# A change to a kernel

A Trainium2 kernel in raw Bass. Each change is traced through the code before it is run; then its result is given, and at the end why.

## The inputs

From the reference program:

~~~python
kernel_name = 'mk_xattn_ffn_d1_seqx_r2_b9cb98'
~~~

The reference program's inputs, by name, type and shape:

~~~text
x: float32 [16, 512, 512]
ctx_1024: float32 [16, 120, 512]
L0_xattn_Wq: float32 [512, 512]
L0_xattn_Wk: float32 [512, 512]
L0_xattn_Wv: float32 [512, 512]
L0_xattn_Wo: float32 [512, 512]
L0_ffn_w_gate: float32 [1536, 512]
L0_ffn_w_up: float32 [1536, 512]
L0_ffn_w_down: float32 [512, 1536]
~~~

## The kernel

This version passes the check below. Parts that the changes do not touch are left out, as marked.

~~~python
import numpy as np
import concourse.bass as bass
from concourse import mybir
from contextlib import ExitStack
FP32 = mybir.dt.float32
FP16 = mybir.dt.float16
I16 = mybir.dt.int16
I32 = mybir.dt.int32
ALU = mybir.AluOpType
ACT = mybir.ActivationFunctionType
AX = mybir.AxisListType
B, S, D, NH, SK, F = 16, 512, 512, 16, 120, 1536
NO = F // 128
NU = 4 * B
NC = 3 * B
QMAX = 32767.0
# ... lines 17 to 19 left out
TOP = 16384.0
XS = 1024.0
WTOP = 2340.0
# ... lines 23 to 31 stand in the diff
    first = sum(n for t, n in KV_STEPS.items() if t < s)
    return range(first, first + KV_STEPS.get(s, 0))
def rotations():
# ... lines 35 to 59 left out
def build(nc, x, ctxt, wq, wk, wv, wo, w_gate, w_up, w_down, cosq, sinq, cosk, sink, eye, out, scr):
    x1_d, g_d, gq_d, up_d, xt_d, wt_d, sr_d = scr
    stack = ExitStack()
    with stack:
        def sem(name):
            return stack.enter_context(nc.semaphore(name))
        def sems(name, n):
            return [sem(f"{name}{i}") for i in range(n)]
        def sbuf(st, name, shape, dt=FP32):
            return st.enter_context(nc.sbuf_tensor(name, shape, dt))
        def sbufs(st, name, n, shape, dt=FP32):
            return [sbuf(st, f"{name}{i}", shape, dt) for i in range(n)]
        PB = stack.enter_context(nc.psum_tensor("banks", [128, 8, 512], FP32))
        bank = [PB[:, i, :] for i in range(8)]
        BQ_, BO_, BP_, BS_ = bank[4], bank[5], bank[6], bank[7]
        id32 = sbuf(stack, "id32", [128, 128])
# ... lines 76 to 78 left out
        gm = sbuf(stack, "gm", [128, 16])
        uns = sbuf(stack, "uns", [128, 32])
        mh = sbuf(stack, "mh", [128, 4])
        ones = sbuf(stack, "ones", [1, 128])
        amr = sbuf(stack, "amr", [1, 10])
        W0 = sbuf(stack, "W0", [128, 12288], FP16)
        XA = sbufs(stack, "XA", 2, [128, 4, 512])
# ... lines 86 to 93 left out
        s_am = sem("s_am")
        s_at = sem("s_at")
        s_ar = sem("s_ar")
        s_ab = sem("s_ab")
# ... lines 98 to 120 left out
        s_vu = sem("s_vu")
# ... lines 122 to 154 left out
        s_gt = sem("s_gt")
        s_gx = sem("s_gx")
        s_gb = sem("s_gb")
# ... lines 158 to 183 left out
        s_ev = sem("s_ev")
# ... lines 185 to 188 left out
        s_gqd = sems("s_gqd", 2)
        s_sq = sem("s_sq")
        s_gs = sem("s_gs")
# ... lines 192 to 197 stand in the diff
        s_al = sems("s_al2", 3)
        s_bl = sems("s_bl", 3)
        s_ls = sem("s_ls")
# ... lines 201 to 209 left out
        s_dmm = sem("s_dmm")
        s_dxr = sems("s_dxr", 2)
        s_dy = sem("s_dy")
# ... lines 213 to 219 stand in the diff
        RW = sbuf(st, "RW", [128, 2048])
        RX = sbuf(st, "RX", [128, 4, 512])
        WK = XC
# ... lines 223 to 230 left out
        amc = sbuf(st, "amc", [128, 9])
        cun = sbuf(st, "cun", [128, 4, 4])
        vmx = sbuf(st, "vmx", [128, 4])
        vun = sbuf(st, "vun", [128, 4])
        qsc = sbuf(st, "qsc", [128, 1])
        X, ST = XA[0], XA[1][:].rearrange("p j d -> p (j d)").bitcast(FP16).rearrange("p (a j d) -> p a j d", a=2, j=4)
        XT = [a[:].rearrange("p a j (k t) -> p a j k t", t=128) for a in XD]
        KR = [W0[:, 3840 * g:3840 * g + 3840].bitcast(FP32).rearrange("p (c n) -> p c n", c=4) for g in range(3)]
# ... lines 239 to 241 left out
        QR = sbufs(st, "QR", 8, [128, 512])
# ... lines 243 to 290 left out
        ct_banks = PB[:, 0:4, :].rearrange("p j (k t) -> p (j k) t", t=128)[:, :, 0:SK]
        def kv_empty(e, i):
            if i % 8 < 4:
                e.wait_ge(s_qe, ROT["k", i] + 1)
            else:
                e.wait_ge(s_ve, 4 * (i // 8) + i % 8 - 3)
# ... lines 297 to 312 left out
        def sp_x_load(e, b):
            if b:
                e.wait_ge(s_xlo, 2 * b)
            e.dma_start(X[:], x1_rows(b)).then_inc(s_x, 16)
# ... lines 317 to 324 left out
        def dma_recip(e, u):
# ... lines 326 to 331 left out
            to, sem_, _ = rb(u)
            e.dma_start(to, sr_d[1 + b % 2, 4 * c:4 * c + 4, :].unsqueeze(1).to_broadcast([4, 32, 512])).then_inc(sem_, 16)
# ... lines 334 to 343 left out
        def sp_attention(e):
            e.dma_start(id32[:], eye).then_inc(s_id, 16)
            sp_ctx_load(e, 0)
            e.dma_start(WLD[0], wk.rearrange("(k p) e -> p k e", p=128)).then_inc(s_wld[0], 16)
# ... lines 348 to 350 left out
            e.dma_start(WLD[1], wq.rearrange("(k p) e -> p k e", p=128)).then_inc(s_wld[1], 16)
            for a, t in ((cq, cosq), (sq, sinq)):
                e.dma_start(a[:], t).then_inc(s_tab, 16)
            e.dma_start(WLD[2], wv.rearrange("(k p) e -> p k e", p=128)).then_inc(s_wld[2], 16)
# ... lines 355 to 358 left out
            for s in range(NSTEP):
# ... lines 360 to 372 left out
                    dma_sums_in(e, b - 2)
                if s < NU:
                    sp_swap(e, ROT["q", s], 512)
# ... lines 376 to 389 stand in the diff
                    if u < NU - 4:
                        dma_recip(e, u)
                if c == 3 and 0 <= b - 2 < B - 1:
# ... lines 393 to 422 left out
        def pe_amax(e, n):
            if n == 0:
                e.wait_ge(s_id, 16)
            e.wait_ge(s_am, n + 1)
            e.transpose(PB[0:1, AMAX_BANK[n], 0:128], amc[:, n:n + 1], id32[:]).then_inc(s_at, 1)
        def pe_amax_all(e, n):
            if n == 0:
                e.wait_ge(s_const, NCONST)
            e.wait_ge(s_ar, n + 1)
            e.matmul(PB[:, AMAX_BANK[n], 128 + n:129 + n], ones[:], amr[0:1, n:n + 1], start=True, stop=True).then_inc(s_ab, 1)
        def pe_turn_ctx(e, g):
# ... lines 434 to 438 left out
            for j in range(4):
                for k in range(4):
                    t = e.transpose(PB[:, j, k * 128:k * 128 + SK], CX[0:SK, j, k * 128:(k + 1) * 128], id32[0:SK, 0:SK])
            t.then_inc(s_tp, 1)
        def pe_turn_x(e, h):
# ... lines 444 to 446 left out
            for j in range(2 * h, 2 * h + 2):
                for k in range(4):
                    t = e.transpose(PB[:, j, k * 128:(k + 1) * 128], X[:, j, k * 128:(k + 1) * 128], id32[:])
            t.then_inc(s_tp, 1)
        def pe_kv(e, i, s=-1):
            g, r = divmod(i, 8)
            pk = bank[kv_bank(i)]
            if i >= 2:
                kv_empty(e, i - 2)
# ... lines 456 to 477 left out
        def pe_scores(e, u):
# ... lines 479 to 489 left out
            for g in range(4):
                e.matmul(PB[0:SK, g, :], KR[g0][32 * g:32 * g + 32, c, bb * SK:(bb + 1) * SK], QR[u % 8][32 * g:32 * g + 32, :],
                         start=True, stop=False)
            for g in range(4):
                t = e.matmul(PB[0:SK, g, :], selM[32 * g:32 * g + 32, c, :], MT[32 * g:32 * g + 32, :], start=False, stop=True)
# ... lines 495 to 513 left out
        def pe_largest(e, u):
# ... lines 515 to 524 left out
            for j in range(4):
                for g in range(4):
                    t = e.matmul(PB[:, g, j * SK:(j + 1) * SK], QR[u % 8][32 * g:32 * g + 32, j * 128:(j + 1) * 128],
                                 KR[g0][32 * g:32 * g + 32, c, bb * SK:(bb + 1) * SK], start=True, stop=True)
            t.then_inc(s_sm, 1)
        def pe_turn_largest(e, b):
            e.wait_ge(s_qe, ROT["q", min(NU - 1, 4 * b + 6)] + 1)
            e.wait_ge(s_mx, 4 * b + 4)
            for j in range(4):
                t = e.transpose(BQ_[:, j * 128:(j + 1) * 128], MX[:, j, :, :].rearrange("p g r -> p (g r)"), id32[:])
            t.then_inc(s_mt, 1)
        def pe_output(e, u):
# ... lines 537 to 543 left out
            else:
                e.wait_ge(s_wlo, 4)
                e.wait_ge(s_vu, 3)
# ... lines 547 to 555 left out
        def pe_values(e, u):
            b, c = divmod(u, 4)
            e.wait_ge(s_p, u + 1)
# ... lines 559 to 567 stand in the diff
                h = 4 * c + g
                t = e.matmul(BP_[32 * g:32 * g + 32, :], V[0:SK, b, h * 32:h * 32 + 32], P[0:SK, g, :], start=True, stop=True)
            t.then_inc(s_pv, 1)
# ... lines 571 to 575 left out
        def pe_attention(e):
            pe_turn_ctx(e, 0)
            for n in (0, 1):
                pe_amax(e, n)
                pe_amax_all(e, n)
# ... lines 581 to 583 left out
            pe_amax(e, 2)
            pe_amax_all(e, 2)
            pe_turn_x(e, 1)
            pe_kv(e, 3)
# ... lines 588 to 594 stand in the diff
                    for j in range(4):
                        for k in range(4):
                            t = e.transpose(PB[:, j, k * 128:(k + 1) * 128], XA[0][:, j, k * 128:(k + 1) * 128], id32[:])
                    t.then_inc(s_tx, 1)
                if 0 <= s - 7 < NU:
# ... lines 600 to 612 stand in the diff
                    pe_amax(e, amax)
                for i in kv[:1]:
                    pe_kv(e, i, s)
                if 0 <= s - 2 < NU:
                    pe_largest(e, s - 2)
                if amax is not None:
                    pe_amax_all(e, amax)
# ... lines 620 to 628 left out
            e.wait_ge(s_g, 1)
            e.transpose(PB[0:1, 6, 0:128], gm[:, 14:15], id32[:]).then_inc(s_gt, 1)
            e.wait_ge(s_gx, 1)
            e.matmul(PB[:, 6, 128:129], ones[:], amr[0:1, 9:10], start=True, stop=True).then_inc(s_gb, 1)
# ... lines 633 to 637 left out
        def act_ctx(e, g):
            e.wait_ge(s_cu, 4 * g + 2)
            if g < 2:
                e.wait_ge(s_tp, (1, 4)[g])
                if g:
                    e.wait_ge(s_wlo, 3)
                e.activation(ct_part(g, 0), ct_banks, ACT.Copy, scale=cun[:, g, 1:2]).then_inc(s_chi, 1)
                return
            if g == 2:
                e.wait_ge(s_const, NCONST)
            else:
                e.wait_ge(s_ct, 16)
            e.activation(CS[0:SK, 0, :, :], CX[0:SK], ACT.Copy, scale=cun[0:SK, g, 1:2]).then_inc(s_chi, 1)
# ... lines 651 to 667 left out
        def act_normal(e, b):
            e.wait_ge(s_lnb, b + 1)
            for j in range(4):
                e.activation(X[:, j, :], X[:, j, :], ACT.Identity, bias=rs1[b % 2][:, 4 + j:5 + j],
                             scale=rs1[b % 2][:, j:j + 1]).then_inc(s_ln, 1)
        def act_x_high(e, b):
            if b == 0:
                for h in range(2):
                    e.wait_ge(s_tp, 2 + h)
                    e.activation(XD[0][:, 0, 2 * h:2 * h + 2, :], PB[:, 2 * h:2 * h + 2, :], ACT.Copy, scale=XS).then_inc(s_xhi, 1)
# ... lines 678 to 681 left out
            for h in range(2):
                e.activation(ST[:, 0, 2 * h:2 * h + 2, :], X[:, 2 * h:2 * h + 2, :], ACT.Copy, scale=XS).then_inc(s_xhi, 1)
        def act_attention(e):
            act_ctx(e, 0)
# ... lines 686 to 693 left out
            for s in range(NSTEP):
# ... lines 695 to 697 left out
                if 0 <= u < NU:
# ... lines 699 to 703 left out
                    e.activation(P[0:SK], PB[0:SK, 0:4, :], ACT.Exp, scale=SM_SCALE).then_inc(s_p, 1)
                if s < NU:
                    n = ROT["q", s]
                    e.wait_ge(s_q, s + 1)
                    if s == 0:
# ... lines 709 to 717 stand in the diff
                for u in normal_at(s):
                    nb, nc_ = divmod(u, 4)
                    e.wait_ge(s_an, u + 1)
# ... lines 721 to 726 left out
                if c == 2 and 0 <= b - 1 < B:
                    e.wait_ge(s_mt, b)
                    if b >= 2:
                        e.wait_ge(s_c1, 4 * (b - 2) + 4)
# ... lines 731 to 739 stand in the diff
                if s == 2 or c == 1 and 2 <= b + 1 < B:
                    act_x_high(e, b + 1)
                for k in range(12):
# ... lines 743 to 766 left out
        def dve_amax(e, n):
            e.wait_ge(s_at, n + 1)
            e.tensor_reduce(amr[0:1, n:n + 1], PB[0:1, AMAX_BANK[n], 0:128], AX.X, ALU.max).then_inc(s_ar, 1)
        def dve_ctx_max(e, g):
            e.wait_ge(s_cx, 16 * (g + 1))
            if g == 0:
                e.wait_ge(s_const, NCONST)
            n = AMAX.index(f"ctx{g}")
            e.tensor_reduce(amc[0:SK, n:n + 1], CX[0:SK], AX.XY, ALU.max, apply_absolute_value=True).then_inc(s_am, 1)
        def dve_ctx_unit(e, g):
            n = AMAX.index(f"ctx{g}")
            e.wait_ge(s_ab, n + 1)
            e.tensor_scalar(cun[:, g, 0:1], PB[:, AMAX_BANK[n], 128 + n:129 + n], 1.0 / TOP, 1e-30, ALU.mult, ALU.max).then_inc(s_cu, 1)
            e.wait_ge(s_cu, 4 * g + 1)
            e.reciprocal(cun[:, g, 1:2], cun[:, g, 0:1]).then_inc(s_cu, 1)
        def dve_ctx_low(e, g):
            e.wait_ge(s_chi, g + 1)
            e.wait_ge(s_cu, 4 * g + 2)
            if g < 2:
                e.scalar_tensor_tensor(ct_part(g, 1), ct_banks, cun[:, g, 1:2], ct_part(g, 0), ALU.mult, ALU.subtract).then_inc(s_clo, 1)
                return
            e.scalar_tensor_tensor(CS[0:SK, 1, :, :].rearrange("p j d -> p (j d)"), CX[0:SK].rearrange("p j d -> p (j d)"),
                                   cun[0:SK, g, 1:2], CS[0:SK, 0, :, :].rearrange("p j d -> p (j d)"),
                                   ALU.mult, ALU.subtract).then_inc(s_clo, 1)
# ... lines 791 to 797 left out
        def dve_w_max(e, m):
            n = AMAX.index(("wk", "wq", "wv", "wo")[m])
            e.wait_ge(s_wld[m], 16)
            e.tensor_reduce(amc[:, n:n + 1], WLD[m], AX.XY, ALU.max, apply_absolute_value=True).then_inc(s_am, 1)
        def dve_w_unit_of(e, m):
            n = AMAX.index(("wk", "wq", "wv", "wo")[m])
            e.wait_ge(s_ab, n + 1)
            e.tensor_scalar(wsc[:, m, 2:3], PB[:, AMAX_BANK[n], 128 + n:129 + n], 1.0 / TOP, 1e-30, ALU.mult, ALU.max).then_inc(s_wsc, 1)
            e.wait_ge(s_wsc, 2 * m + 1)
            e.reciprocal(wsc[:, m, 3:4], wsc[:, m, 2:3]).then_inc(s_wsc, 1)
        def dve_w_low(e, m):
            e.wait_ge(s_whi, m + 1)
            e.scalar_tensor_tensor(wpart[m][:, 1, :, :].rearrange("p k e -> p (k e)"), WLD[m].rearrange("p k e -> p (k e)"),
                                   wsc[:, m, 3:4], wpart[m][:, 0, :, :].rearrange("p k e -> p (k e)"),
                                   ALU.mult, ALU.subtract).then_inc(s_wlo, 1)
        def dve_rope_add(e, n):
            what, i = ROTS[n]
            e.wait_ge(s_rm2, n + 1)
            if what == "q":
                e.tensor_tensor(QR[i % 8][:], QR[i % 8][:], QW[n % 2][:], ALU.add).then_inc(s_radd, 1)
            else:
                g, r = divmod(i, 8)
                e.tensor_tensor(KR[g][:, r, :], KR[g][:, r, :], QW[n % 2][:, 0:4 * SK], ALU.add).then_inc(s_radd, 1)
        def dve_x_stats(e, b):
# ... lines 822 to 824 left out
            for j in range(4):
                e.bn_stats(st1[b % 2][:, j, :], X[:, j, :]).then_inc(s_lst, 1)
# ... lines 827 to 836 left out
        def dve_x_low(e, b):
            for h in range(2):
                e.wait_ge(s_xhi, 2 * b + h + 1)
                if b == 0:
                    e.scalar_tensor_tensor(XD[0][:, 1, 2 * h:2 * h + 2, :], PB[:, 2 * h:2 * h + 2, :], XS,
                                           XD[0][:, 0, 2 * h:2 * h + 2, :], ALU.mult, ALU.subtract).then_inc(s_xlo, 1)
                    continue
                e.scalar_tensor_tensor(ST[:, 1, 2 * h:2 * h + 2, :], X[:, 2 * h:2 * h + 2, :], XS, ST[:, 0, 2 * h:2 * h + 2, :],
# ... lines 845 to 850 left out
        def dve_v_max(e, g):
            e.wait_ge(s_ve, 4 * g + 4)
            e.tensor_reduce(vmx[0:SK, g:g + 1], V[0:SK, 4 * g:4 * g + 4, :], AX.XY, ALU.max, apply_absolute_value=True).then_inc(s_vmx, 1)
        def dve_w_scale(e, k, ld, s_, n, q):
# ... lines 855 to 857 left out
            e.tensor_reduce(q[:, 0:16], v3(ld), AX.X, ALU.max, apply_absolute_value=True).then_inc(s_wv1, 1)
# ... lines 859 to 861 left out
            e.tensor_reduce(q[:, 64:65], q[:, 16:32], AX.X, ALU.max).then_inc(s_wv2, 1)
            e.wait_ge(s_wv2, 6 * k + 2)
            e.tensor_scalar(uns[:, k:k + 1], q[:, 64:65], 1.0 / WTOP, None, ALU.mult).then_inc(s_wv2, 1)
            e.wait_ge(s_wv2, 6 * k + 3)
            e.reciprocal(q[:, 65:66], uns[:, k:k + 1]).then_inc(s_wv2, 1)
            e.wait_ge(s_wv2, 6 * k + 4)
            e.tensor_scalar(q[:, 48:64], q[:, 16:32], q[:, 65:66], None, ALU.mult).then_inc(s_wv2, 1)
            e.reciprocal(q[:, 32:48], q[:, 16:32]).then_inc(s_wv2, 1)
# ... lines 870 to 876 left out
        def dve_attention(e):
            e.wait_ge(s_id, 16)
            e.tensor_reduce(m4[:], id32[:].rearrange("p (g r) -> p r g", g=4)[:, 0:4, :], AX.X, ALU.max).then_inc(s_sel, 1)
            e.wait_ge(s_sel, 1)
            e.tensor_scalar(selM[:], m4[:].unsqueeze(2).to_broadcast([128, 4, SK]), -MS, None, ALU.mult).then_inc(s_sel, 1)
            dve_ctx_max(e, 0)
            dve_amax(e, 0)
            dve_ctx_unit(e, 0)
            dve_w_max(e, 0)
            dve_amax(e, 1)
            dve_w_unit_of(e, 0)
            dve_key_unit(e, 0)
            dve_ctx_low(e, 0)
            dve_w_low(e, 0)
            dve_x_stats(e, 0)
            dve_x_shift(e, 0)
            dve_w_max(e, 1)
            dve_amax(e, 2)
# ... lines 895 to 917 stand in the diff
                    e.wait_ge(s_o, u + 1)
                    e.wait_ge(s_xr[u % 2], 16 * (u // 2 + 1))
                    if u >= 2:
                        e.wait_ge(s_x1d[u % 2], 16 * (u // 2))
                        e.wait_ge(s_st2, 3 * (u - 2) + 3)
# ... lines 923 to 928 stand in the diff
                    dve_rope_add(e, ROT["q", s - 1])
                    for i in kv_at(s - 1):
                        if i % 8 < 4:
                            dve_rope_add(e, ROT["k", i])
                for u in normal_at(s):
                    if u >= NU - 4:
                        to, sem_, n = rb(u)
                        e.wait_ge(sem_, n)
                        e.wait_ge(s_a, u + 1)
                        e.tensor_tensor(A[:, u % 6, :], A[:, u % 6, :], to, ALU.mult).then_inc(s_an, 1)
                for u in output_at(s - 1):
                    ob, j = divmod(u, 4)
                    e.wait_ge(s_x1, u + 1)
                    if j == 0 and ob >= 2:
                        e.wait_ge(s_mv2, ob - 1)
                    e.bn_stats(st2[:, ob % 2, j, :], X1[u % 2]).then_inc(s_st2, 1)
                    e.tensor_reduce(xmx[:, u:u + 1], X1[u % 2], AX.X, ALU.max).then_inc(s_st2, 1)
# ... lines 946 to 953 stand in the diff
                    e.wait_ge(s_sm, u + 1)
                    if u == 0:
                        e.wait_ge(s_const, NCONST)
                    if mc == 0 and mb:
# ... lines 958 to 987 stand in the diff
                    if b == 2:
                        e.wait_ge(s_vu, 2)
                    e.reciprocal(RG[:], RG[:]).then_inc(s_rr, 1)
                    e.wait_ge(s_rr, 2 * (b - 2) + 1)
                    e.tensor_scalar(RG[:], RG[:], vun[:, 1:2], None, ALU.mult).then_inc(s_rr, 1)
# ... lines 993 to 1015 left out
            e.tensor_reduce(gm[:, 14:15], amx[:], AX.X, ALU.max).then_inc(s_g, 1)
            e.wait_ge(s_gt, 1)
            e.tensor_reduce(amr[0:1, 9:10], PB[0:1, 6, 0:128], AX.X, ALU.max).then_inc(s_gx, 1)
            e.wait_ge(s_gb, 1)
            e.tensor_scalar(gm[:, 0:1], PB[:, 6, 128:129], 1.0 / QMAX, 1e-12, ALU.mult, ALU.max).then_inc(s_g, 1)
            e.wait_ge(s_g, 2)
            e.reciprocal(gm[:, 1:2], gm[:, 0:1]).then_inc(s_g, 1)
            e.wait_ge(s_x1d[0], 16 * (NU // 2))
            e.wait_ge(s_x1d[1], 16 * (NU // 2))
            e.tensor_scalar(uns[:, 0:12], uns[:, 0:12], gm[:, 0:1], None, ALU.mult).then_inc(s_g, 1)
        def pool_rope_cosine(e, n):
            what, i = ROTS[n]
            if what == "q":
                v, to, cc = (lambda a: a[:]), QR[i % 8][:], cq[:]
            else:
                v = lambda a: a[:, 0:4 * SK].rearrange("p (b s) -> p b s", b=4)
                to = KR[i // 8][:, i % 8, :].rearrange("p (b s) -> p b s", b=4)
# ... lines 1033 to 1038 left out
            e.tensor_tensor(to, v(qe(n)), cc, ALU.mult).then_inc(s_rm1, 1)
# ... lines 1040 to 1055 left out
        def pool_attention(e):
            e.memset(amc[:], 0.0).then_inc(s_const, 1)
            e.memset(ones[:], 1.0).then_inc(s_const, 1)
            e.memset(mh[:], -0.5).then_inc(s_const, 1)
            e.memset(vmx[:], 0.0).then_inc(s_const, 1)
# ... lines 1061 to 1071 left out
            for s in range(NSTEP):
                b, c = divmod(s, 4)
                for u in normal_at(s):
                    if u < NU - 4:
                        to, sem_, n = rb(u)
                        e.wait_ge(sem_, n)
                        e.wait_ge(s_a, u + 1)
                        e.tensor_tensor(A[:, u % 6, :], A[:, u % 6, :], to, ALU.mult).then_inc(s_an, 1)
# ... lines 1080 to 1094 left out
                for ob in deviations_at(s):
                    q = rs2[:, 4 * ob:4 * ob + 4]
                    e.wait_ge(s_mv2, ob + 1)
                    e.tensor_scalar(q, mv2[:, 4 * ob:4 * ob + 4, 1], 1e-5, 1.0, ALU.add, ALU.mult).then_inc(s_rs2, 1)
                    e.wait_ge(s_rs2, 2 * ob + 1)
# ... lines 1100 to 1113 left out
        amf, arf = sbuf(stack, "amf", [128, 194]), sbuf(stack, "arf", [128, 194])
# ... lines 1115 to 1119 left out
        OB = sbufs(st, "OB", 3, [128, 4, 512])
        GL, GQ = sbufs(st, "GL", 2, [128, 2048]), sbufs(st, "GQ", 2, [128, 2048], I16)
        SG = sbuf(st, "SG", [128, 2048])
        SQ, GS = sbufs(st, "SQ", 2, [128, 2048], I32), sbufs(st, "GS", 2, [128, 2048])
        PR = sbuf(st, "PR", [128, 4, 512])
# ... lines 1125 to 1127 left out
        j_ld = [SG[:, 512 * i:512 * i + 512] for i in range(3)]
        PRf = PR[:].rearrange("p a t -> p (a t)")
# ... lines 1130 to 1167 left out
        def sp_gate(e):
            e.wait_ge(s_g, 4)
# ... lines 1170 to 1172 left out
            for i in range(B):
# ... lines 1174 to 1181 left out
                for m in range(3 * i, 3 * i + 3):
# ... lines 1183 to 1191 left out
                    e.wait_ge(s_ev, 4 * m + 4)
                    e.dma_start(chunk(g_d, m), flat(OB[m % 3][:])).then_inc(s_ob[m % 3], 16)
# ... lines 1194 to 1197 left out
        def pe_product(e, w, i, ot):
# ... lines 1199 to 1206 left out
            if k >= 8:
                e.wait_ge(s_ev, k - 7)
# ... lines 1209 to 1219 left out
        def act_evict(e, w, i, ot):
# ... lines 1221 to 1223 left out
            if r == 0 and n >= 3:
# ... lines 1225 to 1227 left out
                else:
                    e.wait_ge(s_ur, n - 2 - NC)
                    e.wait_ge(s_pr, n - 2 - NC)
            e.activation(OB[n % 3][:, r, :], bank[(k + 4) % 8][:], ACT.Copy, scale=uns[:, 12 * w + ot:12 * w + ot + 1]).then_inc(s_ev, 1)
        def act_gate(e):
            e.wait_ge(s_g, 4)
# ... lines 1234 to 1261 left out
        def dve_first_levels(e):
# ... lines 1263 to 1267 left out
            for kk in range(4):
                e.tensor_scalar(XI[:, :, kk * 128:(kk + 1) * 128], PB[:, 0:4, kk * 128:(kk + 1) * 128], gm[:, 1:2], None,
# ... lines 1270 to 1273 left out
        def dve_job(e, t):
# ... lines 1275 to 1280 left out
            elif k is None:
                q = dsc[:, m, :]
                e.wait_ge(s_jld[t % 3], n)
                e.tensor_reduce(q[:, 0:16], v3(j_ld[t % 3]), AX.X, ALU.max, apply_absolute_value=True).then_inc(s_ds, 1)
# ... lines 1285 to 1287 left out
                e.reciprocal(q[:, 0:16], q[:, 16:32]).then_inc(s_ds, 1)
                if m == ND - 1:
                    e.wait_ge(s_ds, 3 * ND)
                    e.tensor_reduce(gm[:, 12:13], dsc[:, :, 16:32], AX.XY, ALU.max).then_inc(s_dun, 1)
            else:
                if m == 0:
                    e.wait_ge(s_dap, 1)
                    e.tensor_scalar(uns[:, 24:25], gm[:, 13:14], 1.0 / WTOP, None, ALU.mult).then_inc(s_dun, 1)
                    e.wait_ge(s_dun, 2)
                    e.reciprocal(uns[:, 25:26], uns[:, 24:25]).then_inc(s_dun, 1)
                    e.wait_ge(s_dun, 3)
                e.tensor_scalar(dsc[:, m, 16:32], dsc[:, m, 16:32], uns[:, 25:26], None, ALU.mult).then_inc(s_dt, 1)
# ... lines 1300 to 1302 left out
        def dve_gate(e):
            e.wait_ge(s_g, 4)
            dve_first_levels(e)
            for i in range(B):
                if i + 1 < B:
                    dve_levels(e, i + 1)
                for m in range(3 * i, 3 * i + 3):
                    e.wait_ge(s_ev, 4 * m + 4)
                    e.tensor_reduce(amx[:, m:m + 1], flat(OB[m % 3][:]), AX.X, ALU.max, apply_absolute_value=True).then_inc(s_gr, 1)
# ... lines 1312 to 1314 left out
            e.tensor_scalar(uns[:, 12:24], uns[:, 12:24], gm[:, 0:1], None, ALU.mult).then_inc(s_dun, 1)
            e.wait_ge(s_gr, NC)
            e.tensor_reduce(gm[:, 14:15], amx[:, 0:NC], AX.X, ALU.max).then_inc(s_g, 1)
            e.wait_ge(s_ga, 1)
            e.tensor_scalar(gm[:, 2:3], gm[:, 15:16], 1.0 / QMAX, 1e-12, ALU.mult, ALU.max).then_inc(s_g, 1)
            e.wait_ge(s_g, 6)
            e.reciprocal(gm[:, 3:4], gm[:, 2:3]).then_inc(s_g, 1)
        def pool_gate(e):
            e.wait_ge(s_g, 4)
# ... lines 1324 to 1329 left out
            for t in range(NJ):
# ... lines 1331 to 1334 left out
                elif m == ND - 1:
                    e.wait_ge(s_dun, 1)
                    e.partition_all_reduce(gm[:, 13:14], gm[:, 12:13], 128, bass.bass_isa.ReduceOp.max).then_inc(s_dap, 1)
            e.wait_ge(s_g, 5)
            e.partition_all_reduce(gm[:, 15:16], gm[:, 14:15], 128, bass.bass_isa.ReduceOp.max).then_inc(s_ga, 1)
# ... lines 1340 to 1355 left out
        def sp_up(e):
            for i in range(B):
                for ot in range(NO):
# ... lines 1359 to 1372 left out
                    if ot % 4 == 3:
                        n = NC + m
                        e.wait_ge(s_ev, 4 * n + 4)
                        e.dma_start(chunk(up_d, m), flat(OB[n % 3][:])).then_inc(s_ob[n % 3], 16)
# ... lines 1377 to 1387 left out
        def act_gated(e, m):
            e.wait_ge(s_gl[m % 2], 16 * (m // 2 + 1))
            if m == 0:
                e.wait_ge(s_g, 7)
            if m >= 2:
                e.wait_ge(s_gs, m - 1)
# ... lines 1394 to 1396 left out
            if m >= 1:
                e.wait_ge(s_sq, 2 * m)
            e.activation(SG[:], GQ[m % 2][:], ACT.Sigmoid, scale=gm[:, 2:3]).then_inc(s_sq, 1)
            e.wait_ge(s_sq, 2 * m + 1)
            e.activation(SQ[m % 2][:], SG[:], ACT.Copy, scale=65536.0).then_inc(s_sq, 1)
# ... lines 1402 to 1410 left out
        def dve_gated(e, m):
            e.wait_ge(s_sq, 2 * m + 2)
            if m >= 2:
                e.wait_ge(s_pr, m - 1)
                e.wait_ge(s_gsm, m - 1)
            e.scalar_tensor_tensor(GS[m % 2][:], SQ[m % 2][:], 65535.0, GQ[m % 2][:], ALU.min, ALU.mult).then_inc(s_gs, 1)
            e.wait_ge(s_gs, m + 1)
            e.tensor_reduce(amg[:, m:m + 1], GS[m % 2][:], AX.X, ALU.max, apply_absolute_value=True).then_inc(s_gsm, 1)
        def dve_up(e):
            for i in range(B):
                for ot in range(NO):
# ... lines 1422 to 1427 left out
                    ob = OB[n % 3]
                    if r == 3 and m < NC - 1:
                        e.wait_ge(s_ev, 4 * n + 4)
                        e.tensor_reduce(amu[:, m:m + 1], flat(ob[:]), AX.X, ALU.max, apply_absolute_value=True).then_inc(s_ur, 1)
                        e.wait_ge(s_pr, m + 1)
                        e.tensor_reduce(amf[:, 4 * m:4 * m + 4], PR[:], AX.X, ALU.max, apply_absolute_value=True).then_inc(s_prm, 1)
# ... lines 1434 to 1442 stand in the diff
            e.tensor_reduce(amf[:, 192:193], amu[:, 0:NC + 3], AX.X, ALU.max).then_inc(s_g, 1)
            e.wait_ge(s_ga, 2)
            e.tensor_scalar(gm[:, 4:5], arf[:, 192:193], 1.0 / QMAX, 1e-12, ALU.mult, ALU.max).then_inc(s_g, 1)
            e.wait_ge(s_g, 10)
            e.reciprocal(gm[:, 5:6], gm[:, 4:5]).then_inc(s_g, 1)
            e.tensor_scalar(gm[:, 6:7], arf[:, 193:194], gm[:, 2:3], 1.0 / QMAX, ALU.mult, ALU.mult).then_inc(s_g, 1)
            e.wait_ge(s_g, 12)
            e.tensor_scalar(gm[:, 6:7], gm[:, 6:7], 1e-12 * 65536.0, None, ALU.max).then_inc(s_g, 1)
            e.wait_ge(s_g, 13)
            e.reciprocal(gm[:, 7:8], gm[:, 6:7]).then_inc(s_g, 1)
# ... lines 1453 to 1456 left out
            e.wait_ge(s_g, 14)
            e.tensor_scalar(gm[:, 7:8], gm[:, 7:8], gm[:, 2:3], None, ALU.mult).then_inc(s_g, 1)
        def pool_up(e):
            for m in range(NC - 2):
                e.wait_ge(s_ev, 4 * (NC + m) + 4)
                e.wait_ge(s_gs, m + 1)
# ... lines 1463 to 1480 stand in the diff
        st.close()
        st = stack.enter_context(ExitStack())
        WD = WT0.rearrange("p (r c) a k o -> p r c a k o", r=4)
# ... lines 1484 to 1504 left out
        def one_sp(e):
# ... lines 1506 to 1511 left out
            e.dma_start(LA[:, 0:512], gq_v[bass.ds(vb, 1), bass.ds(vk, 1), :, :].rearrange("b k p t -> p (b k t)")).then_inc(s_ls, 16)
            e.dma_start(LB[:, 0:512], up_v[bass.ds(vb, 1), bass.ds(vk, 1), :, :].rearrange("b k p t -> p (b k t)")).then_inc(s_ls, 16)
# ... lines 1514 to 1530 left out
        def look_dve(e, m, w=2048):
# ... lines 1532 to 1540 left out
            e.tensor_reduce(amx[:, m:m + 1], GSc[:, 0:w], AX.X, ALU.max, apply_absolute_value=True).then_inc(s_lv, 1)
# ... lines 1542 to 1565 left out
                    looks(e, name, look, sem_, inc_, m, 16)
                if finish:
                    finish(e)
# ... lines 1569 to 1574 stand in the diff
            for m in range(3, 6):
                sp_load_pair(e, m)
            for i in range(B):
# ... lines 1578 to 1588 left out
        def pe_rows(e, i, j, c):
            k = 4 * i + j
            pk = bank[k % 8]
            e.wait_ge(s_dol, tiles(3 * i + c))
            if c == 0 and k >= 8:
                e.wait_ge(s_dy, k - 7)
            for a, wa in ((0, 0), (1, 0), (0, 1)):
                for o4 in range(4):
                    ot = 4 * c + o4
                    t = e.matmul(pk[:].rearrange("p (r n) -> p r n", r=4), OH[i % 2][:, a, ot, j * 128:(j + 1) * 128],
                                 WD[:, :, c, wa, o4, :], start=(ot == 0 and a == 0 and wa == 0),
                                 stop=(c == 2 and wa == 1 and o4 == 3))
            if c == 2:
                t.then_inc(s_dmm, 1)
        def pe_first_rows(e):
            for o4 in range(4):
                for a, wa in ((0, 0), (0, 1), (1, 0)):
                    e.wait_ge((s_doh, s_dol)[a], o4 + 1)
                    for j in range(4):
# ... lines 1608 to 1621 stand in the diff
            if m >= 1:
                e.wait_ge(s_dsq, 2 * m)
            e.activation(SGd[:], AL[m % 3], ACT.Sigmoid, scale=gm[:, 2:3]).then_inc(s_dsq, 1)
            e.wait_ge(s_dsq, 2 * m + 1)
            if m >= 1:
                e.wait_ge(s_dgs, m)
            e.activation(SQd[:], SGd[:], ACT.Copy, scale=65536.0).then_inc(s_dsq, 1)
        def act_levels(e, m):
            e.wait_ge(s_dgs, m + 1)
            if m >= 2:
                e.wait_ge(s_doq, tiles(m - 2))
            e.activation(AQ[m % 2][:], GSd[:], ACT.Copy, scale=gm[:, 7:8]).then_inc(s_daq, 1)
        def act_high(e, m):
            i, c = divmod(m, 3)
            if m == 0:
                for r in range(4):
                    e.wait_ge(s_doq, r + 1)
                    e.activation(OH[0][:, 0, r, :], OQ[0][:, r * 512:(r + 1) * 512], ACT.Copy).then_inc(s_doh, 1)
                return
            e.wait_ge(s_doq, tiles(m))
            if i >= 2:
                e.wait_ge(s_dmm, 4 * (i - 2) + 4)
            e.activation(OH[i % 2][:, 0, 4 * c:4 * c + 4, :].rearrange("p a t -> p (a t)"), OQ[m % 2][:], ACT.Copy).then_inc(s_doh, 1)
        def act_down(e):
            e.wait_ge(s_g, 15)
            act_sigmoid(e, 0)
# ... lines 1648 to 1659 stand in the diff
            if m >= 1:
                e.wait_ge(s_daq, m)
            e.scalar_tensor_tensor(GSd[:], SQd[:], 65535.0, AL[m % 3], ALU.min, ALU.mult).then_inc(s_dgs, 1)
            e.wait_ge(s_bl[m % 3], 16 * (m // 3 + 1))
            if m >= 2:
                e.wait_ge(s_doq, tiles(m - 2))
            e.tensor_scalar(BQ[m % 2][:], BL[m % 3], gm[:, 5:6], None, ALU.mult).then_inc(s_dbq, 1)
        def dve_product(e, m):
# ... lines 1668 to 1674 left out
            if m + 1 < NC:
                dve_gate_up(e, m + 1)
# ... lines 1677 to 1679 left out
        def dve_first_product(e):
            def low(r):
                e.wait_ge(s_doh, r + 1)
                e.tensor_tensor(OH[0][:, 1, r, :], OQ[0][:, r * 512:(r + 1) * 512], OH[0][:, 0, r, :], ALU.subtract).then_inc(s_dol, 1)
            e.wait_ge(s_daq, 1)
            e.wait_ge(s_dbq, 1)
            for r in range(4):
                q = slice(r * 512, (r + 1) * 512)
                e.scalar_tensor_tensor(OQ[0][:, q], AQ[0][:, q], gm[:, 10:11], BQ[0][:, q], ALU.mult, ALU.mult).then_inc(s_doq, 1)
# ... lines 1689 to 1695 stand in the diff
            e.wait_ge(s_dxr[i % 2], 16 * (i // 2 + 1))
            if j == 0 and i >= 2:
                e.wait_ge(s_dyd[i % 2], 16 * (i // 2))
            e.scalar_tensor_tensor(Y[i % 2][:, j, :], bank[k % 8][:], gm[:, 11:12], XRd[i % 2][:, j, :], ALU.mult, ALU.add).then_inc(s_dy, 1)
        def dve_down(e):
            e.wait_ge(s_g, 15)
# ... lines 1702 to 1704 left out
            e.tensor_reduce(ux[:, 192:193], ux[:, 0:192], AX.X, ALU.max).then_inc(s_cand, 1)
# ... lines 1706 to 1713 left out
            e.tensor_reduce(ms[:, 0:3], um[:], AX.X, ALU.add).then_inc(s_cand, 1)
# ... lines 1715 to 1717 left out
            e.tensor_reduce(uc[:, 0, :], ux[:, 0:192].rearrange("p (c r) -> p c r", r=4), AX.X, ALU.max).then_inc(s_cand, 1)
            e.wait_ge(s_cand, 10)
            e.scalar_tensor_tensor(uc[:, 1, :], uc[:, 0, :], ux[:, 193:194], pw[:].rearrange("p a b -> p (a b)"),
                                   ALU.is_ge, ALU.mult).then_inc(s_cand, 1)
            e.wait_ge(s_cand, 11)
            e.tensor_reduce(ms[:, 3:6], uc[:, 1, :].rearrange("p (a b) -> p a b", a=3), AX.X, ALU.add).then_inc(s_cand, 1)
# ... lines 1724 to 1738 stand in the diff
                dve_out(e, 0, j)
            for i in range(1, B):
                for j in range(4):
# ... lines 1742 to 1756 stand in the diff
            sp_attention(e)
            sp_gate(e)
            sp_up(e)
# ... lines 1760 to 1771 left out
            dve_down(e)
        @block.gpsimd
        def _(e):
# ... lines 1775 to 1781 stand in the diff
            pe_gate(e)
            pe_up(e)
            pe_down(e)
# ... lines 1785 to 1821 left out
~~~

## The check

Each version is built for the chip and then run in the instruction-level simulator with its race detector on. The run must end, and the outputs must be finite and agree with the reference within bounds. A version can fail by a data race, a semaphore race, a deadlock, NaN or inf, wrong values, a read of memory that it has not written, or a refusal by the build. The simulator fills memory that was never written with NaN and refuses most reads of bytes that still belong to an earlier tile.

## Change 1, to the kernel above

~~~diff
--- before.py
+++ after.py
@@ -23,9 +23,9 @@
 THREE = ((0, 0), (0, 1), (1, 0))
 NSTEP = NU + 12
 LATE = NU - 8
-KV_STEPS = {-1: 4, 1: 3, 2: 4, 3: 3, 4: 3, 5: 3, 6: 3, 7: 3, 8: 3, 9: 3}
-AMAX = ("ctx0", "wk", "wq", "wv", "ctx1", "ctx2", "ctx3", "wo", "v")
-AMAX_BANK = (7, 7, 7, 7, 7, 7, 7, 5, 5)
+KV_STEPS = {-1: 4, 2: 2, 3: 3, 4: 3, 5: 4, 6: 3, 7: 4, 8: 4, 9: 5}
+AMAX = ("ctx0", "wk", "wq", "wv", "ctx1", "ctx2", "ctx3", "v", "wo")
+AMAX_BANK = (7, 7, 7, 7, 6, 7, 7, 5, 5)
 NW, ND, NJ = 36, 12, 36
 NCONST = 8
 def kv_at(s):
@@ -192,6 +192,7 @@
         s_gsm = sem("s_gsm")
         s_ur = sem("s_ur")
         s_pr = sem("s_pr")
+        s_prd = sem("s_prd")
         s_prm = sem("s_prm")
         s_pw = sem("s_pw")
         s_cand = sem("s_cand")
@@ -213,7 +214,6 @@
         s_dyd = sems("s_dyd", 2)
         s_g = sem("s_g")
         s_ga = sem("s_ga")
-        s_lm = sem("s_lm")
         st = stack.enter_context(ExitStack())
         WQ = sbuf(st, "WQ", [128, 2, 4, 512], FP16)
         WO = XC
@@ -376,14 +376,14 @@
                 for i in kv_at(s):
                     if i % 8 < 4:
                         sp_swap(e, ROT["k", i], 4 * SK)
-                if s == 1:
+                if s == 2:
                     sp_ctx_load(e, 2)
-                if s == 3:
+                if s == 4:
                     sp_ctx_turn(e, 2)
                     sp_ctx_load(e, 3)
                 if s == 6:
                     sp_ctx_turn(e, 3)
-                if s == 8:
+                if s == 9:
                     e.wait_ge(s_v, 12)
                     e.dma_start(WLD[3], wo.rearrange("(k p) e -> p k e", p=128)).then_inc(s_wld[3], 16)
                 for u in normal_at(s + 1):
@@ -559,9 +559,9 @@
             if u:
                 e.wait_ge(s_a, u)
             else:
-                kv_empty(e, 25)
+                kv_empty(e, 21)
             if u in (1, 2):
-                kv_empty(e, (27, 31)[u - 1])
+                kv_empty(e, (25, 31)[u - 1])
             if c == 0:
                 e.wait_ge(s_ve, b + 1)
             for g in range(4):
@@ -588,7 +588,7 @@
             for s in range(NSTEP):
                 b, c = divmod(s, 4)
                 kv = list(kv_at(s))
-                amax = {2: 5, 5: 6, 10: 7, 11: 8}.get(s)
+                amax = {4: 5, 6: 6, 11: 7, 12: 8}.get(s)
                 if s == 72:
                     e.wait_ge(s_qn, 4)
                     e.wait_ge(s_p, NU)
@@ -600,13 +600,13 @@
                     pe_scores(e, s - 7)
                 if s < NU:
                     pe_queries(e, s)
-                if s == 0:
-                    pe_amax(e, 3)
-                    pe_amax_all(e, 3)
                 if s == 1:
                     pe_turn_ctx(e, 1)
-                    pe_amax(e, 4)
-                    pe_amax_all(e, 4)
+                    kv_empty(e, 3)
+                    for n in (3, 4):
+                        pe_amax(e, n)
+                    for n in (3, 4):
+                        pe_amax_all(e, n)
                 if amax is not None:
                     if amax == 7:
                         kv_empty(e, 31)
@@ -709,9 +709,8 @@
                         e.wait_ge(s_qsc, 1)
                     act_rope_in(e, n)
                     e.activation(QE[n % 2][:], BQ_, ACT.Copy, scale=qsc[:]).then_inc(s_qe, 1)
-                if s == 0:
+                if s == 1:
                     act_split(e, 2)
-                if s == 1:
                     act_ctx(e, 1)
                 for i in kv[:1]:
                     act_kv(e, i)
@@ -731,9 +730,9 @@
                     e.activation(MT[:], BQ_, ACT.Copy, scale=1.0 / MS).then_inc(s_mte, 1)
                 for i in kv[1:]:
                     act_kv(e, i)
-                if s in (2, 5):
-                    act_ctx(e, {2: 2, 5: 3}[s])
-                if s == 10:
+                if s in (4, 6):
+                    act_ctx(e, {4: 2, 6: 3}[s])
+                if s == 12:
                     act_split(e, 3)
                 if s == 1 or c == 0 and 2 <= b + 1 < B:
                     act_normal(e, b + 1)
@@ -895,23 +894,20 @@
             dve_w_unit_of(e, 1)
             e.wait_ge(s_wsc, 3)
             e.tensor_scalar(qsc[:], wsc[:, 1, 2:3], 1.0 / XS, None, ALU.mult).then_inc(s_qsc, 1)
-            dve_rope_add(e, 0)
             dve_x_low(e, 0)
             dve_w_low(e, 1)
+            dve_w_max(e, 2)
+            dve_rope_add(e, 0)
             dve_rope_add(e, 1)
-            dve_w_max(e, 2)
+            dve_ctx_max(e, 1)
             dve_amax(e, 3)
+            dve_amax(e, 4)
             dve_w_unit_of(e, 2)
             dve_value_unit(e, 0)
-            dve_rope_add(e, 2)
-            dve_ctx_max(e, 1)
-            dve_amax(e, 4)
             dve_ctx_unit(e, 1)
             dve_key_unit(e, 1)
             dve_value_unit(e, 1)
-            dve_w_low(e, 2)
-            dve_ctx_low(e, 1)
-            dve_rope_add(e, 3)
+            dve_rope_add(e, 2)
             for s in range(NSTEP):
                 b, c = divmod(s, 4)
                 for u in output_at(s - 1):
@@ -923,6 +919,8 @@
                     e.scalar_tensor_tensor(X1[u % 2], o_bank(u), vun[:, 2:3], XR[u % 2], ALU.mult, ALU.add).then_inc(s_x1, 1)
                 if s == 0:
                     dve_x_stats(e, 1)
+                    dve_w_low(e, 2)
+                    dve_rope_add(e, 3)
                 if s == 1:
                     dve_x_shift(e, 1)
                 if 1 <= s <= NU:
@@ -946,8 +944,8 @@
                     e.tensor_reduce(xmn[:, u:u + 1], X1[u % 2], AX.X, ALU.min).then_inc(s_st2, 1)
                     if u >= NU - 1:
                         dve_x1_aggregate(e, ob)
-                if s in (2, 5, 10, 11):
-                    dve_amax(e, {2: 5, 5: 6, 10: 7, 11: 8}[s])
+                if s in (4, 6, 11, 12):
+                    dve_amax(e, {4: 5, 6: 6, 11: 7, 12: 8}[s])
                 u = s - 2
                 if 0 <= u < NU:
                     mb, mc = divmod(u, 4)
@@ -958,30 +956,33 @@
                         e.wait_ge(s_mt, mb)
                     e.tensor_reduce(MX[:, :, :, mc].rearrange("p j g -> p g j"),
                                     PB[:, 0:4, 0:4 * SK].rearrange("p g (j s) -> p g j s", j=4), AX.X, ALU.max).then_inc(s_mx, 1)
-                if s in (1, 4):
-                    dve_ctx_max(e, {1: 2, 4: 3}[s])
-                if s in (2, 5):
-                    g = {2: 2, 5: 3}[s]
+                if s == 1:
+                    dve_ctx_low(e, 1)
+                if s in (3, 5):
+                    dve_ctx_max(e, {3: 2, 5: 3}[s])
+                if s in (4, 6):
+                    g = {4: 2, 6: 3}[s]
                     dve_ctx_unit(e, g)
                     dve_key_unit(e, g)
                     dve_value_unit(e, g)
                     dve_ctx_low(e, g)
-                if s in (3, 5, 8):
-                    dve_v_max(e, {3: 0, 5: 1, 8: 2}[s])
-                if s == 9:
-                    dve_w_max(e, 3)
+                if s in (4, 6, 9):
+                    dve_v_max(e, {4: 0, 6: 1, 9: 2}[s])
                 if s == 10:
-                    dve_w_unit_of(e, 3)
                     dve_v_max(e, 3)
                     e.wait_ge(s_vmx, 4)
-                    e.tensor_reduce(amc[:, 8:9], vmx[:], AX.X, ALU.max).then_inc(s_am, 1)
+                    e.tensor_reduce(amc[:, 7:8], vmx[:], AX.X, ALU.max).then_inc(s_am, 1)
                 if s == 11:
-                    e.wait_ge(s_ab, 9)
-                    e.tensor_scalar(vun[:, 0:1], PB[:, AMAX_BANK[8], 136:137], 1.0 / TOP, 1e-30, ALU.mult, ALU.max).then_inc(s_vu, 1)
+                    dve_w_max(e, 3)
+                    e.wait_ge(s_ab, 8)
+                    e.tensor_scalar(vun[:, 0:1], PB[:, AMAX_BANK[7], 135:136], 1.0 / TOP, 1e-30, ALU.mult, ALU.max).then_inc(s_vu, 1)
                     e.wait_ge(s_vu, 1)
                     e.reciprocal(vun[:, 1:2], vun[:, 0:1]).then_inc(s_vu, 1)
+                if s == 12:
+                    dve_w_unit_of(e, 3)
                     e.wait_ge(s_wsc, 7)
                     e.tensor_scalar(vun[:, 2:3], vun[:, 0:1], wsc[:, 3, 2:3], None, ALU.mult).then_inc(s_vu, 1)
+                if s == 13:
                     dve_w_low(e, 3)
                 if c == 3 and 0 <= b - 2 < B:
                     e.wait_ge(s_rl, 16 * (b - 1))
@@ -1434,9 +1435,11 @@
                     if m == NC - 1:
                         e.wait_ge(s_ev, 4 * n + r + 1)
                         e.tensor_reduce(amu[:, m + r:m + r + 1], ob[:, r, :], AX.X, ALU.max, apply_absolute_value=True).then_inc(s_ur, 1)
-                        e.wait_ge(s_pr, NC + r)
-                        e.tensor_reduce(amf[:, 4 * m + r:4 * m + r + 1], SG[:, r * 512:(r + 1) * 512], AX.X, ALU.max,
-                                        apply_absolute_value=True).then_inc(s_prm, 1)
+                        e.wait_ge(s_gs, NC)
+                        e.wait_ge(s_prm, m)
+                        e.tensor_tensor(PR[:, r, :], GS[m % 2][:, r * 512:(r + 1) * 512], ob[:, r, :], ALU.mult).then_inc(s_prd, 1)
+                        e.wait_ge(s_prd, r + 1)
+                        e.tensor_reduce(amf[:, 4 * m + r:4 * m + r + 1], PR[:, r, :], AX.X, ALU.max, apply_absolute_value=True).then_inc(s_prm, 1)
             e.wait_ge(s_gsm, NC)
             e.tensor_reduce(amf[:, 193:194], amg[:], AX.X, ALU.max).then_inc(s_g, 1)
             e.wait_ge(s_ur, NC + 3)
@@ -1463,18 +1466,13 @@
                 if m >= 1:
                     e.wait_ge(s_prm, m)
                 e.tensor_tensor(PR[:], GS[m % 2][:].rearrange("p (a t) -> p a t", a=4), OB[(NC + m) % 3][:], ALU.mult).then_inc(s_pr, 1)
-            for m in (NC - 2, NC - 1):
-                e.wait_ge(s_gs, m + 1)
-                if m == NC - 2:
-                    e.wait_ge(s_prm, m)
-                else:
-                    e.wait_ge(s_sq, 2 * NC)
-                for r in range(4):
-                    e.wait_ge(s_ev, 4 * (NC + m) + r + 1)
-                    to = PR[:, r, :] if m == NC - 2 else SG[:, r * 512:(r + 1) * 512]
-                    t = e.tensor_tensor(to, GS[m % 2][:, r * 512:(r + 1) * 512], OB[(NC + m) % 3][:, r, :], ALU.mult)
-                    if m == NC - 1 or r == 3:
-                        t.then_inc(s_pr, 1)
+            m = NC - 2
+            e.wait_ge(s_gs, m + 1)
+            e.wait_ge(s_prm, m)
+            for r in range(4):
+                e.wait_ge(s_ev, 4 * (NC + m) + r + 1)
+                t = e.tensor_tensor(PR[:, r, :], GS[m % 2][:, r * 512:(r + 1) * 512], OB[(NC + m) % 3][:, r, :], ALU.mult)
+            t.then_inc(s_pr, 1)
             e.wait_ge(s_g, 9)
             e.wait_ge(s_prm, NC + 3)
             e.partition_all_reduce(arf[:], amf[:], 128, bass.bass_isa.ReduceOp.max).then_inc(s_ga, 1)
@@ -1569,6 +1567,19 @@
         def dve_chosen(e):
             e.wait_ge(s_lv, 5 * NC)
             e.tensor_reduce(gm[:, 14:15], amx[:, 0:NC], AX.X, ALU.max).then_inc(s_g, 1)
+            e.wait_ge(s_gt, 2)
+            e.tensor_reduce(amr[0:1, 9:10], PB[0:1, 7, 0:128], AX.X, ALU.max).then_inc(s_gx, 1)
+            e.wait_ge(s_gb, 2)
+            e.tensor_scalar(gm[:, 13:14], PB[:, 7, 128:129], gm[:, 12:13], 1.0 / QMAX, ALU.mult, ALU.mult).then_inc(s_g, 1)
+            e.wait_ge(s_g, 18)
+            e.tensor_scalar(gm[:, 8:9], gm[:, 13:14], 1e-12, None, ALU.max).then_inc(s_g, 1)
+            e.wait_ge(s_g, 19)
+            e.reciprocal(gm[:, 9:10], gm[:, 8:9]).then_inc(s_g, 1)
+            e.tensor_scalar(gm[:, 11:12], gm[:, 8:9], uns[:, 24:25], None, ALU.mult).then_inc(s_g, 1)
+            e.wait_ge(s_g, 21)
+            e.tensor_scalar(gm[:, 10:11], gm[:, 12:13], gm[:, 9:10], None, ALU.mult).then_inc(s_g, 1)
+            e.wait_ge(s_g, 22)
+            dve_first_product(e)
         def sp_down(e):
             count(e, "sp")
             choose(e, "sp", one_sp, look_sp, s_ls, 32)
@@ -1608,14 +1619,15 @@
                         e.matmul(bank[j][:].rearrange("p (r n) -> p r n", r=4), OH[0][:, a, o4, j * 128:(j + 1) * 128],
                                  WD[:, :, 0, wa, o4, :], start=(o4 == 0 and a == 0 and wa == 0), stop=False)
         def pe_down(e):
+            e.wait_ge(s_g, 17)
+            e.transpose(PB[0:1, 7, 0:128], gm[:, 14:15], id32[:]).then_inc(s_gt, 1)
+            e.wait_ge(s_gx, 2)
+            e.matmul(PB[:, 7, 128:129], ones[:], amr[0:1, 9:10], start=True, stop=True).then_inc(s_gb, 1)
             e.wait_ge(s_wtd, 16 * NO)
             pe_first_rows(e)
-            for c in (1, 2):
-                for j in range(4):
-                    pe_rows(e, 0, j, c)
-            for i in range(1, B):
-                for j in range(4):
-                    for c in range(3):
+            for i in range(B):
+                for c in range(0 if i else 1, 3):
+                    for j in range(4):
                         pe_rows(e, i, j, c)
         def act_sigmoid(e, m):
             e.wait_ge(s_al[m % 3], 16 * (m // 3 + 1))
@@ -1648,12 +1660,12 @@
             count(e, "act")
             choose(e, "act", one_act, look_act, s_la, 2)
             act_levels(e, 0)
+            act_high(e, 0)
             act_sigmoid(e, 1)
-            for m in range(NC):
-                if m:
-                    act_levels(e, m)
-                    if m + 1 < NC:
-                        act_sigmoid(e, m + 1)
+            for m in range(1, NC):
+                act_levels(e, m)
+                if m + 1 < NC:
+                    act_sigmoid(e, m + 1)
                 act_high(e, m)
         def dve_gate_up(e, m):
             e.wait_ge(s_dsq, 2 * m + 2)
@@ -1689,7 +1701,6 @@
                 if r:
                     low(r - 1)
             low(3)
-            dve_gate_up(e, 1)
         def dve_out(e, i, j):
             k = 4 * i + j
             e.wait_ge(s_dmm, k + 1)
@@ -1724,15 +1735,10 @@
             e.wait_ge(s_cand, 12)
             e.tensor_copy(mi[:, 3:6], ms[:, 3:6]).then_inc(s_cand, 1)
             dve_gate_up(e, 0)
+            e.tensor_scalar(gm[:, 12:13], gm[:, 6:7], gm[:, 4:5], 1.0 / 65536.0, ALU.mult, ALU.mult).then_inc(s_g, 1)
             count(e, "dve")
             choose(e, "dve", one_dve, look_dve, s_lv, 5, dve_chosen)
-            e.wait_ge(s_lm, 3)
-            e.reciprocal(gm[:, 9:10], gm[:, 8:9]).then_inc(s_g, 1)
-            e.tensor_scalar(gm[:, 11:12], gm[:, 8:9], uns[:, 24:25], None, ALU.mult).then_inc(s_g, 1)
-            e.wait_ge(s_g, 18)
-            e.tensor_scalar(gm[:, 10:11], gm[:, 12:13], gm[:, 9:10], None, ALU.mult).then_inc(s_g, 1)
-            e.wait_ge(s_g, 19)
-            dve_first_product(e)
+            dve_gate_up(e, 1)
             for m in range(1, 6):
                 dve_product(e, m)
             for j in range(4):
@@ -1742,15 +1748,6 @@
                     if j < 3 and i < B - 1:
                         dve_product(e, 3 * i + 3 + j)
                     dve_out(e, i, j)
-        def pool_down(e):
-            e.wait_ge(s_g, 15)
-            e.tensor_scalar(gm[:, 12:13], gm[:, 6:7], gm[:, 4:5], 1.0 / 65536.0, ALU.mult, ALU.mult).then_inc(s_lm, 1)
-            e.wait_ge(s_g, 16)
-            e.partition_all_reduce(gm[:, 15:16], gm[:, 14:15], 128, bass.bass_isa.ReduceOp.max).then_inc(s_ga, 1)
-            e.wait_ge(s_ga, 3)
-            e.tensor_scalar(gm[:, 13:14], gm[:, 15:16], gm[:, 12:13], 1.0 / QMAX, ALU.mult, ALU.mult).then_inc(s_lm, 1)
-            e.wait_ge(s_lm, 2)
-            e.tensor_scalar(gm[:, 8:9], gm[:, 13:14], 1e-12, None, ALU.max).then_inc(s_lm, 1)
         block = stack.enter_context(nc.Block())
         @block.sync
         def _(e):
@@ -1775,7 +1772,6 @@
             pool_attention(e)
             pool_gate(e)
             pool_up(e)
-            pool_down(e)
         @block.tensor
         def _(e):
             pe_attention(e)
~~~

### Trace

1. The hunks in order.
 - Constants: `KV_STEPS` respread over steps -1..9. `AMAX` swaps "v" and "wo" (indices 7 and 8), and ctx1 moves to bank 6.
 - Semaphores: `s_prd` in, `s_lm` out.
 - `sp_attention`: context loads, turns and the `wo` load come a step or more later.
 - `pe_values`: `kv_empty` indices 21, 25, 31.
 - `pe_attention`: amax at steps 4, 6, 11, 12. Indices 3 and 4 run together at s=1 after `kv_empty(e, 3)`.
 - `act_attention`: `act_split(2)`, `act_ctx` and `act_split(3)` moved.
 - `dve_attention`: prologue reordered; `dve_w_low(2)` and rope add 3 at s=0, `dve_ctx_low(1)` at s=1; v and wo work over s=10..13.
 - `dve_up`/`pool_up`: last chunk's product on the Vector engine, into `PR`.
 - `dve_chosen`, `pe_down`, `pool_down`: the maximum goes through PE bank 7; `s_g` renumbered.
 - `pe_down` row order; `act_down`, `dve_gate_up(1)` moved.

2. `KV_STEPS` trips. 4+2+3+3+4+3+4+4+5 = 32, and the old sum was also 32. Step -1 has 0-3, step 2 has 4,5, step 3 has 6-8, step 4 has 9-11, step 5 has 12-15, step 6 has 16-18, step 7 has 19-22, step 8 has 23-26, step 9 has 27-31. The new 21, 25, 31 in `pe_values` are the largest odd indices issued through steps 7, 8, 9. The old 25, 27, 31 fit the same rule, with odd indices in bank 6. `kv_bank` is left out, but this agrees with even indices in bank 5 and with bank 7 free for amax. Context 2 is turned at s=4 and first used by i=16 at s=6; context 3 is turned at s=6 and used by i=24 at s=8. The counts close.

3. Step 4 deadlock question. With q and keys in rotation order, k8 is 8, q4 is 9, and k9-k11 are 10-12. ACT reaches `act_ctx(2)` after key 11. DVE adds q3 and k8 at the top of s=4, before it waits `s_at` >= 6, `s_ab` >= 6 and `s_chi` >= 3. The printed waits show no cycle. SP waits in `sp_ctx_turn(2)` after that step's swaps.

4. Amax 3 and 4. `s_am` order is ctx0, wk, wq, then `dve_w_max(e, 2)` (4) and `dve_ctx_max(e, 1)` (5), matching indices 3 and 4. The PE transposes to bank 7 and then bank 6. `dve_amax(3)` reads 7 while the PE may write 6. `pe_amax_all(3)` writes 7 after `s_ar` >= 4 while DVE reads 6. `pe_amax_all(4)` writes 6 after `s_ar` >= 5 while `dve_w_unit_of(2)` reads 7. No bank meets two engines. Bank 6 is empty by `kv_empty(e, 3)`. Its next user, i=5, needs wv's low part, and `dve_w_low(2)` follows `dve_ctx_unit(1)` on DVE.

5. `dve_w_low(2)` at DVE s=0 needs `act_split(2)`, now at ACT s=1 after q1's eviction. q1 is rotation 5 and reuses the slot of rotation 1; adds 0-2 are already issued on DVE. `act_ctx(1)` wants `s_wlo` >= 3 and comes after `act_split(2)`. No cycle appears. `dve_ctx_low(1)`, reading banks 0-3, now comes after rope add q0 on DVE. `pe_largest(0)` rewrites those banks at PE s=2; its waits (lines 515-524) are left out, so whether `s_clo` guards it cannot be decided.

6. v and wo. DVE s=10 writes `amc[:, 7:8]`, making `s_am` 8. At s=11, `dve_amax(7)` makes `s_ar` 8, then the MX reduction runs, then:
 `dve_w_max(e, 3)` makes `s_am` 9;
 `e.wait_ge(s_ab, 8)`;
 `e.tensor_scalar(vun[:, 0:1], PB[:, AMAX_BANK[7], 135:136], ...)` reads bank 5 on all partitions.
 The PE at s=12 runs `pe_amax(8)`: `e.wait_ge(s_am, n + 1)` is `s_am` >= 9, then a transpose into `PB[0:1, AMAX_BANK[8], 0:128]`, also bank 5.

7. Does anything hold that transpose until the vun read ends? The wait it takes is met by `dve_w_max(3)`, which is issued before the read. `s_ab` = 8 came from the PE's own s=11. `pe_scores(5)` and `pe_queries(12)` precede it; their needs (old rotations, the maxima, banks 0-3 emptied by MX 9) lie before `dve_w_max(3)` on DVE. Their left-out waits could matter only by naming something after the vun read. The printed `s_vu` waits are `pe_output`'s `e.wait_ge(s_vu, 3)` and DVE's own. Rope add q11 is on DVE s=12, but `pe_largest(10)` uses q10 and comes after `pe_amax`.

8. Check against the old order. wo's maximum was raised at s=9, and `dve_w_unit_of(3)` read bank 5 at s=10 before the v maximum raised `s_am` to 9. The wait for 9 then implied the read was over. The swap lost that. The bytes differ (columns 0-127 of partition 0 against column 135), but the Trainium skill's PSUM page says two engines on one bank and quadrant collide even at different addresses. PE write and DVE read meet in quadrant 0 of bank 5, and DVE's read is issued directly behind the instruction that releases the PE.

9. wo onwards. `dve_w_unit_of(3)` at s=12 follows `s_ab` 9; `act_split(3)` is at ACT s=12 and `dve_w_low(3)` at DVE s=13. First outputs need all four normalised pieces of batch 0, whose reciprocals are made at DVE s=11. SP's `normal_at(s + 1)` loop precedes its `c == 3` block, so these come around s=13 or later. `output_at` is left out; a cycle there is unlikely.

10. Up tail. NC = 48. Pool increments `s_pr` 46+1 = 47 times, and DVE's m=46 waits 47. For m=47 DVE waits `s_prm` >= 47, then writes `PR[:, r, :]` and waits `s_prd` r+1. The total `s_prm` is 47+4 = 51 = NC+3, which Pool awaits. This closes.

11. Down. `s_g` 16 is gm12 and 17 is gm14; the PE waits 17, transposes into bank 7, and `s_gt`, `s_gx`, `s_gb` reach 2. Then 18 gm13, 19 gm8, 20 and 21, 22 gm10, each waited before use. Bank 7 is next written by k=7, whose tiles come from later DVE work. Row order c-outer keeps four groups in four separate banks, and `s_dmm` still rises in k order. ACT's `act_high(0)` needs `s_doq`, from `dve_first_product`, which needs `s_daq` 1 from `act_levels(0)` just before it. No cycle is visible. `s_lm` has no printed use left.

12. Weighing: the space, counts and later reductions close. The pair in steps 6-8 is unordered on the printed lines, in one bank and quadrant. The item of step 5 is only possible and is of the same kind. The forecast is a PSUM bank conflict on bank 5 between the PE transpose for wo and the DVE read for v. What remains in doubt is a left-out PE wait.

Verdict before the run: it fails with a data race (chance of passing: 30 in 100).

### Result

The version failed with a data race.

~~~text
PsumBankConflict: PSUM bank conflict (core 0): PE WRITE(banks) and the earlier DVE READ(banks) both use PSUM bank 5, partitions 0-31, and nothing orders them: the earlier instruction is DVE instruction #135 and engine PE is only synchronized with DVE instructions through #134.
Prior Instruction I-6952 : DVE TensorScalarPtr wait:S[s_ab]>=8 out=[dt.float32@vun_set:[[4, 128], [1, 1]]] in=[dt.float32@banks_set+2695:[[4096, 128], [1, 1]], 0.00006103515625, 0.000000000000000000000000000001] op0=AluOpType.mult reverse0=False op1=AluOpType.max reverse1=False apply_transpose=False is_tensor_scalar_addr=False is_scalar_tensor_tensor=False is_tensor_tensor_scan=False negate_second_output=False  update:S[s_vu]++1
Current Instruction I-13632 :  PE Matmult wait:S[s_am]>=9 out=[dt.float32@banks_set+2560:[[4096, 1], [1, 128]]] in=[dt.float32@id32_set:[[128, 128], [1, 128]], dt.float32@amc_set+8:[[9, 128], [1, 1]]] start_tensor_calc=True stop_tensor_calc=True is_transpose=True tile_size=(128, 32) tile_position=(0, 0)  update:S[s_at]++1
~~~

## Trying a fix

Steps 6 to 8 found it. The earlier instruction, DVE #135, is the `vun[:, 0:1]` read of bank 5 after `s_ab` >= 8. The current one is `pe_amax(8)`'s transpose, waiting on `s_am` >= 9, which `dve_w_max(e, 3)` supplies as #134, before that read.

~~~diff
--- before.py
+++ after.py
@@ -974,9 +974,9 @@
                     e.tensor_reduce(amc[:, 7:8], vmx[:], AX.X, ALU.max).then_inc(s_am, 1)
                 if s == 11:
-                    dve_w_max(e, 3)
                     e.wait_ge(s_ab, 8)
                     e.tensor_scalar(vun[:, 0:1], PB[:, AMAX_BANK[7], 135:136], 1.0 / TOP, 1e-30, ALU.mult, ALU.max).then_inc(s_vu, 1)
                     e.wait_ge(s_vu, 1)
                     e.reciprocal(vun[:, 1:2], vun[:, 0:1]).then_inc(s_vu, 1)
+                    dve_w_max(e, 3)
                 if s == 12:
                     dve_w_unit_of(e, 3)
~~~

`dve_w_max(e, 3)` now follows DVE's own wait for `s_vu` >= 1, so `s_am` = 9 implies that the bank 5 read is complete. No count changes. `s_ab` = 8 comes from the PE's step 11, which needs only `s_am` = 8, so no cycle is added. The remaining risk is a fault hidden behind this one, in the first outputs against `dve_w_low(e, 3)` at step 13 or in the rebuilt down phase; the printed waits there close. Chance of passing: 82 in 100.

The patched version passed the check.

The patched version passed the check and was not run on a chip. The patch cures the fault and changes no count, but the wo maximum is now issued only after the `vun` read has completed and the reciprocal has been issued. "needs only `s_am` = 8" is false: the PE's step 11 also waits `s_ar` >= 8 and `kv_empty(e, 31)`. "the printed waits there close" guesses at the left-out `output_at` and its waits.

## Why change 1 failed

The rule is the Trainium skill's, from its PSUM page: two engines in one bank and quadrant collide even at different addresses. Before the change, wo's maximum came at s=9 and `dve_w_unit_of(e, 3)` read bank 5 at s=10, ahead of the v reduction that raised `s_am` to 9. A chip could be harmed: overlapping accesses raise `PSUM_COLLISION`, and the read can return wrong data, here the value scale.

The trace in hindsight. Steps 6 to 8 decided it and hold. The result settles the doubt of steps 7 and 12: no left-out PE wait orders the pair.

Step 1 is false in one detail: it says the context turns come a step or more later, but `sp_ctx_turn(e, 3)` stays at s=6, and the loads and the turn that do move come exactly one step later. Step 2 places that turn correctly, so the verdict does not rest on the slip. Recounted: `KV_STEPS` sums to 32 before and after; `s_pr` reaches 47 and `s_prm` 51; `s_g` reaches 22.

Steps 2 to 5, 7, 9 and 11 leaned on left-out lines, and step 9's "unlikely" was a guess. Step 5's open question about banks 0-3 does not stand as a fault: the patched version leaves those lines alone and passes the check.

To carry over. When a change reorders reductions that share a PSUM bank, check for each two accesses by different engines to one bank and quadrant, unless both orders are already excluded, that some wait, direct or by way of another engine, holds the later one until the earlier one has completed. An increment made by an instruction issued just before the earlier access does not show that it has completed.
